# Edge phase: PSUM banks reallocated between the MLP and the folded window sums, deeper one-hot buffering, and a reordered tensor-engine step

A Trainium2 kernel in raw Bass, reviewed for correctness before it was run.

## The reference

~~~python
import numpy as np
import jax
import jax.numpy as jnp
def _softmax(x, axis=-1):
    return jax.nn.softmax(x, axis=axis)
def _gelu(x):
    return jax.nn.gelu(x, approximate=True)
def _silu(x):
    return jax.nn.silu(x)
def _sigmoid(x):
    return jax.nn.sigmoid(x)
def _layernorm(x, axis=-1, eps=1e-05):
    m = jnp.mean(x, axis=axis, keepdims=True)
    v = jnp.var(x, axis=axis, keepdims=True)
    return (x - m) / jnp.sqrt(v + eps)
def _scatter_add(tgt, idx, src, axis=0):
    return tgt.at[idx].add(src)
def _segment_sum(src, seg, n):
    return jax.ops.segment_sum(src, seg, n)
kernel_name = 'mk_gnn_resnorm_d1_gnn_r8_10d2af'
def setup_inputs(seed: int=0):
    np.random.seed(seed)
    _w = jnp.asarray
    def _rec_inputs():
        import jax
        import jax.numpy as jnp
        _gk = jax.random.key(seed)
        x = -0.0003713 + 1 * jax.random.normal(jax.random.fold_in(_gk, 1), (6250, 256), jnp.float32)
        _s = jax.random.randint(jax.random.fold_in(_gk, 2), (100000,), 0, 6250, jnp.int32)
        _d = jax.random.randint(jax.random.fold_in(_gk, 3), (100000,), 0, 6250, jnp.int32)
        _loop = jnp.arange(6250, dtype=jnp.int32)
        src = jnp.concatenate([_s, _d, _loop])
        dst = jnp.concatenate([_d, _s, _loop])
        _o = jnp.argsort(dst, stable=True)
        src = src[_o]
        dst = dst[_o]
        edge_attr_16 = -0.000153872 + 1.00011 * jax.random.normal(jax.random.fold_in(_gk, 11), (206250, 16), jnp.float32)
        edge_attr_4 = 0.0007022 + 0.999661 * jax.random.normal(jax.random.fold_in(_gk, 12), (206250, 4), jnp.float32)
        return (x, src, dst, edge_attr_16, edge_attr_4)
    x, src, dst, edge_attr_16, edge_attr_4 = _rec_inputs()
    def _L0_gnn_setup():
        import jax, jax.numpy as jnp
        import numpy as np
        N, E, C, R, HID = (6250, 62500, 64, 16, 64)
        key = jax.random.key(seed)
        ks = jax.random.split(key, 24)
        g = lambda k, shape, s=1.0: jax.random.normal(k, shape, dtype=jnp.float32) * s
        cs = C ** (-0.5)
        inp = {'h': g(ks[0], (N, 4 * C)), 'edge_index': jax.random.randint(ks[1], (2, E), 0, N), 'edge_sh': g(ks[2], (E, 4)), 'edge_rbf': g(ks[3], (E, R)), 'W_up0': g(ks[4], (C, C), cs), 'W_up1': g(ks[5], (C, C), cs), 'M1': g(ks[6], (R, HID), R ** (-0.5)), 'M2': g(ks[7], (HID, HID), HID ** (-0.5)), 'M3': g(ks[8], (HID, HID), HID ** (-0.5)), 'M4': g(ks[9], (HID, 4 * C), HID ** (-0.5)), 'W_lin0': g(ks[10], (C, C), cs), 'W_lin1': g(ks[11], (C, C), cs), 'Wsc0': g(ks[12], (C, C), cs), 'Wsc1': g(ks[13], (C, C), cs), 'Wc0': g(ks[14], (C, 5)), 'Wc1': g(ks[15], (C, 4)), 'WB0': g(ks[16], (C, C), cs), 'WB1': g(ks[17], (C, C), cs), 'gamma0': jnp.ones((C,), jnp.float32), 'beta0': jnp.zeros((C,), jnp.float32), 'gamma1': jnp.ones((C,), jnp.float32)}
        return inp
    _L0_gnn_all = _L0_gnn_setup()
    _L0_gnn_in = {k: v for k, v in _L0_gnn_all.items() if k in ('W_up0', 'W_up1', 'M1', 'M2', 'M3', 'M4', 'W_lin0', 'W_lin1', 'Wsc0', 'Wsc1', 'Wc0', 'Wc1', 'WB0', 'WB1', 'gamma0', 'beta0', 'gamma1')}
    del _L0_gnn_all
    return {'x': x, 'src': src, 'dst': dst, 'edge_attr_16': edge_attr_16, 'edge_attr_4': edge_attr_4, 'L0_gnn_W_up0': _L0_gnn_in['W_up0'], 'L0_gnn_W_up1': _L0_gnn_in['W_up1'], 'L0_gnn_M1': _L0_gnn_in['M1'], 'L0_gnn_M2': _L0_gnn_in['M2'], 'L0_gnn_M3': _L0_gnn_in['M3'], 'L0_gnn_M4': _L0_gnn_in['M4'], 'L0_gnn_W_lin0': _L0_gnn_in['W_lin0'], 'L0_gnn_W_lin1': _L0_gnn_in['W_lin1'], 'L0_gnn_Wsc0': _L0_gnn_in['Wsc0'], 'L0_gnn_Wsc1': _L0_gnn_in['Wsc1'], 'L0_gnn_Wc0': _L0_gnn_in['Wc0'], 'L0_gnn_Wc1': _L0_gnn_in['Wc1'], 'L0_gnn_WB0': _L0_gnn_in['WB0'], 'L0_gnn_WB1': _L0_gnn_in['WB1'], 'L0_gnn_gamma0': _L0_gnn_in['gamma0'], 'L0_gnn_beta0': _L0_gnn_in['beta0'], 'L0_gnn_gamma1': _L0_gnn_in['gamma1']}
def reference(x, src, dst, edge_attr_16, edge_attr_4, L0_gnn_W_up0, L0_gnn_W_up1, L0_gnn_M1, L0_gnn_M2, L0_gnn_M3, L0_gnn_M4, L0_gnn_W_lin0, L0_gnn_W_lin1, L0_gnn_Wsc0, L0_gnn_Wsc1, L0_gnn_Wc0, L0_gnn_Wc1, L0_gnn_WB0, L0_gnn_WB1, L0_gnn_gamma0, L0_gnn_beta0, L0_gnn_gamma1):
    import jax
    import jax.numpy as jnp
    def _L0_gnn_ref(h, edge_index, edge_sh, edge_rbf, W_up0, W_up1, M1, M2, M3, M4, W_lin0, W_lin1, Wsc0, Wsc1, Wc0, Wc1, WB0, WB1, gamma0, beta0, gamma1):
        import jax, jax.numpy as jnp
        import numpy as np
        N, E, C, R, HID = (6250, 62500, 64, 16, 64)
        n = h.shape[0]
        h0 = h[:, :C]
        h1 = h[:, C:].reshape(n, C, 3)
        up0 = h0 @ W_up0
        up1 = jnp.einsum('ncx,cd->ndx', h1, W_up1)
        r = jax.nn.silu(edge_rbf @ M1)
        r = jax.nn.silu(r @ M2)
        r = jax.nn.silu(r @ M3)
        tpw = (r @ M4).reshape(-1, 4, C)
        snd, rcv = (edge_index[0], edge_index[1])
        x0 = up0[snd]
        x1 = up1[snd]
        sh0 = edge_sh[:, 0]
        sh1 = edge_sh[:, 1:]
        inv3 = 1.0 / jnp.sqrt(jnp.float32(3.0))
        m0e = tpw[:, 0] * x0 * sh0[:, None] + tpw[:, 3] * jnp.einsum('ecx,ex->ec', x1, sh1) * inv3
        m1e = tpw[:, 1][:, :, None] * x0[:, :, None] * sh1[:, None, :] + tpw[:, 2][:, :, None] * x1 * sh0[:, None, None]
        msg0 = jax.ops.segment_sum(m0e, rcv, num_segments=n)
        msg1 = jax.ops.segment_sum(m1e, rcv, num_segments=n)
        A0 = msg0 @ W_lin0
        A1 = jnp.einsum('ncx,cd->ndx', msg1, W_lin1)
        sc0 = h0 @ Wsc0
        sc1 = jnp.einsum('ncx,cd->ndx', h1, Wsc1)
        vv = jnp.sum(A1 * A1, -1)
        B0 = Wc0[:, 0] * A0 + Wc0[:, 1] * A0 * A0 + Wc0[:, 2] * vv + Wc0[:, 3] * A0 ** 3 + Wc0[:, 4] * A0 * vv
        B1 = (Wc1[:, 0] + Wc1[:, 1] * A0 + Wc1[:, 2] * A0 * A0 + Wc1[:, 3] * vv)[..., None] * A1
        o0 = B0 @ WB0 + sc0
        o1 = jnp.einsum('ncx,cd->ndx', B1, WB1) + sc1
        eps = jnp.float32(1e-05)
        mu = jnp.mean(o0, 0)
        xc = o0 - mu
        var = jnp.mean(xc * xc, 0)
        n0 = xc * jax.lax.rsqrt(var + eps) * gamma0 + beta0
        nrm1 = jnp.mean(jnp.sum(o1 * o1, -1) / 3.0, 0)
        n1 = o1 * (jax.lax.rsqrt(nrm1 + eps) * gamma1)[None, :, None]
        return jnp.concatenate([n0, n1.reshape(n, 3 * C)], -1)
    edge_index = jnp.stack([src, dst])
    x = _layernorm(x + _L0_gnn_ref(x, edge_index, edge_attr_4, edge_attr_16, L0_gnn_W_up0, L0_gnn_W_up1, L0_gnn_M1, L0_gnn_M2, L0_gnn_M3, L0_gnn_M4, L0_gnn_W_lin0, L0_gnn_W_lin1, L0_gnn_Wsc0, L0_gnn_Wsc1, L0_gnn_Wc0, L0_gnn_Wc1, L0_gnn_WB0, L0_gnn_WB1, L0_gnn_gamma0, L0_gnn_beta0, L0_gnn_gamma1), axis=-1)
    return x
_drawn_inputs = setup_inputs
def setup_inputs(seed=0):
    import zlib
    import numpy as np
    out = dict(_drawn_inputs(seed))
    spreads = {'L0_gnn_gamma0': (1.0, 0.2), 'L0_gnn_beta0': (0.0, 0.1), 'L0_gnn_gamma1': (1.0, 0.2)}
    factors = {'L0_gnn_Wsc0': 3.198}
    for name, (base, spread) in spreads.items():
        noise = np.random.default_rng([zlib.crc32(name.encode()), seed]).standard_normal(out[name].shape)
        drawn = base * np.exp(spread * noise) if base else spread * noise
        out[name] = jnp.asarray(drawn.astype(out[name].dtype))
    for name, factor in factors.items():
        out[name] = (out[name] * factor).astype(out[name].dtype)
    return out
~~~

## The kernel before

This version passed the check below.

Parts that the change does not touch are left out, as marked.

~~~python
from contextlib import ExitStack
import concourse.bass as bass
from concourse import mybir
P = 128
C = 64
COMP = 4
F = COMP * C
R = 16
N = 6250
E = 206250
G = 4
U = 4
W = 32
SETCOLS = G // 2 * P
GROUPS = -(-E // (U * G * P)) * U
TILES = GROUPS * G
HALF = -(-N // (2 * P)) * P
NODES = 2 * HALF
CH = 320
CHUNKS = HALF // CH
UPT = 5
UPCHUNKS = NODES // (UPT * P)
NTILES = HALF // P
ACCW = NODES + W
EPS = 1e-5
TBLOCK = 101
assert HALF % CH == 0 and CHUNKS % 2 == 0 and UPCHUNKS % 2 == 0 and GROUPS % TBLOCK == 0
LAST_FULL = (N - HALF) // P
LAST_ROWS = N - HALF - LAST_FULL * P
# ... lines 30 to 35 left out
ALU = mybir.AluOpType
ACT = mybir.ActivationFunctionType
X = mybir.AxisListType.X
def first(step, count=1):
    return isinstance(step, int) and step < count
def following(i, b, count=1):
    return (i, b + count) if b + count < U else (i + 1, b + count - U)
def preceding(i, b, count=1):
    return (i, b - count) if b >= count else (i - 1, b - count + U)
SCHEDULE = (
    ((0, 0, 0), (1, 0, 1), (0, 1, 2), (1, 1, 3), (0, 2, 2), (1, 2, 3), (0, 3, 2), (1, 3, 3)),
# ... lines 47 to 49 left out
STARTS = SCHEDULE[0][:4]
STOPS = SCHEDULE[1][-4:]
def build(nc, x_pairs, x_sets, src, dst, sh, rbf, w, out):
    up_table = nc.dram_tensor("up_table", (NODES, F), f32, kind="Internal").ap()
    with ExitStack() as whole:
        def sb(name, shape, dt=f32, ctx=whole):
            return ctx.enter_context(nc.sbuf_tensor(name, shape, dt))
        def sem(name):
            return whole.enter_context(nc.semaphore(name))
# ... lines 59 to 77 left out
def load_weights(nc, w, wts, m1d, m4, wc0, wc1, gamma0, beta0, gamma1, ident, pair, fold, eps, acc, sem):
# ... lines 79 to 85 left out
    with nc.sbuf_tensor("m4_whole", [P, F], f32) as m4_whole, nc.Block() as block:
# ... lines 87 to 118 left out
        def _(sp):
            sp.wait_ge(cleared, 2)
            for tile, a, b in ((UP_A, "W_up0", "W_up1"), (UP_B, "W_up1", "W_up1"), (M2D, "M2", "M2"),
                               (M3D, "M3", "M3"), (WB0D, "WB0", "WB0"), (WB1D, "WB1", "WB1"),
                               (SC0D, "Wsc0", "Wsc0"), (SC1D, "Wsc1", "Wsc1")):
                put(sp, wts[lo, tile, lo], w[a])
                put(sp, wts[hi, tile, hi], w[b])
            put(sp, m1d[0:R, lo], w["M1"])
            put(sp, m1d[R:2 * R, hi], w["M1"])
# ... lines 128 to 146 left out
def project_nodes(nc, x_pairs, wts, up_table, sem):
    loaded = [sem(f"x_loaded{b}") for b in range(2)]
    stored = [sem(f"up_stored{b}") for b in range(2)]
    product = sem("up_product")
    moved = sem("up_moved")
    with ExitStack() as ctx:
        xin = ctx.enter_context(nc.sbuf_tensor("xin", [P, 2, 2, UPT * P], f32))
        up_out = ctx.enter_context(nc.sbuf_tensor("up_out", [P, 2, UPT, F], f32))
        up_ps = ctx.enter_context(nc.psum_tensor("up_ps", [P, 2, UPT + 1, F], f32))
# ... lines 156 to 158 left out
        def _(sp):
            def load(i, b):
                if not first(i):
                    sp.wait_ge(product, i * 2 + b - 1)
                sp.dma_start(xin[:, b, :, :], x_pairs[:, :, bass.ds((i * 2 + b) * (UPT * P), UPT * P)])\
# ... lines 164 to 166 left out
            with sp.Fori(1, UPCHUNKS // 2) as i:
                for b in range(2):
                    load(i, b)
        @block.tensor
        def _(pe):
            def multiply(i, b):
                pe.wait_ge(loaded[b], i * 16 + 16)
                if not first(i):
                    pe.wait_ge(moved, i * 2 + b - 1)
                for t in range(UPT):
                    nc.tensor.matmul(up_ps[:, b, t, 0:P], xin[:, b, 0, t * P:(t + 1) * P],
                                     wts[:, UP_A, :], start=True, stop=True)
                    last = nc.tensor.matmul(up_ps[:, b, t, P:2 * P], xin[:, b, 1, t * P:(t + 1) * P],
                                            wts[:, UP_B, :], start=True, stop=True)
                last.then_inc(product, 1)
            for b in range(2):
                multiply(0, b)
# ... lines 184 to 187 left out
        def _(dve):
            def step(i):
                for b in range(2):
                    if not first(i):
                        dve.wait_ge(stored[b], i * 16)
                    dve.wait_ge(product, i * 2 + b + 1)
                    nc.vector.tensor_copy(up_out[:, b, :, :], up_ps[:, b, 0:UPT, :]).then_inc(moved, 1)
            step(0)
            with dve.Fori(1, UPCHUNKS // 2) as i:
                step(i)
        @block.scalar
        def _(act):
            def step(i):
                for b in range(2):
                    act.wait_ge(moved, i * 2 + b + 1)
                    act.dma_start(rows[:, bass.ds((i * 2 + b) * UPT, UPT), :], up_out[:, b, :, :])\
                       .then_inc(stored[b], 16)
# ... lines 205 to 209 left out
def edge_phase(nc, ctx, src, dst, sh, rbf, up_table, m1d, m4, wts, ident, fold, acc, sem):
    def sb(name, shape, dt=f32):
        return ctx.enter_context(nc.sbuf_tensor(name, shape, dt))
    src_all = sb("src_all", [P, TILES], u32)
    rel = sb("rel", [P, TILES])
    sh_all = sb("sh_all", [P, TILES, COMP])
    start_row = sb("start_row", [1, GROUPS], i32)
    passes = sb("passes", [1, 1], i32)
    columns = sb("columns", [P, W])
    window_prelude(nc, src, dst, sh, src_all, rel, sh_all, start_row, passes, columns, ident, sem)
    idx = sb("idx", [P, U, G], u32)
    rbf_t = sb("rbf_t", [2 * R, 2, SETCOLS])
    hid = sb("hid", [P, 2, SETCOLS])
    whole = sb("whole", [C, 2, 2, SETCOLS])
    parts = sb("parts", [P, 2, 2, SETCOLS], f32r)
    xg = sb("xg", [P, U, G, F])
    prod = sb("prod", [P, 2, G, 8, C])
    onehot = sb("onehot", [P, 2, G, W])
    shot = sb("shot", [P, 2, G, COMP, W])
    quarters = sb("quarters", [P, 2, F])
    mlp_ps = ctx.enter_context(nc.psum_tensor("mlp_ps", [P, 512], f32))
    radial_ps = ctx.enter_context(nc.psum_tensor("radial_ps", [P, 2, G, F], f32))
    sum_ps = ctx.enter_context(nc.psum_tensor("sum_ps", [P, 2, 512], f32))
    fold_ps = ctx.enter_context(nc.psum_tensor("fold_ps", [P, 2, 256], f32))
    rbf_loaded = [sem(f"rbf_loaded{b}") for b in range(2)]
    gathered = [sem(f"gathered{b}") for b in range(U)]
    idx_staged = sem("idx_staged")
    gather_gate = sem("gather_gate")
    mlp_product = sem("mlp_product")
    mlp_active = sem("mlp_active")
    split = sem("split")
    radial_ready = sem("radial_ready")
    onehot_made = sem("onehot_made")
    shot_made = sem("shot_made")
    prod_ready = sem("prod_ready")
    summed = sem("summed")
    moved = sem("moved")
    folded = sem("folded")
    added = sem("added")
    per_pass = [*rbf_loaded, idx_staged, gather_gate, mlp_product, mlp_active, split, radial_ready,
                onehot_made, shot_made, prod_ready, summed, moved, folded, added]
    n_passes = nc.values_load(passes[0:1, 0:1], min_val=1, max_val=N // W + 1)
    with nc.Fori(0, n_passes) as k:
        earlier = k * (16 * G * (GROUPS // U))
        with nc.Block() as block:
            @block.sync
            def _(sp):
                def load(i, b):
                    g = i * U + b
                    if not first(g, 2):
                        sp.wait_ge(mlp_product, (g - 2) * 3 + 1)
                    sp.dma_start(rbf_t[:, b % 2, :], rbf[bass.ds(g, 1), :, :].rearrange("a r c -> r (a c)"))\
                      .then_inc(rbf_loaded[b % 2], 16)
                for b in range(U):
                    load(0, b)
                with sp.Fori(1, GROUPS // U) as i:
                    for b in range(U):
                        load(i, b)
            @block.scalar
            def _(act):
                def stage(i, b):
                    nc.scalar.copy(idx[:, b, :], src_all[:, bass.ds((i * U + b) * G, G)]).then_inc(idx_staged, 1)
                def hidden(i, b, layer):
                    act.wait_ge(mlp_product, (i * U + b) * 3 + layer + 1)
                    if layer < 2:
                        nc.scalar.activation(hid[:, layer, :], mlp_ps[:, 0:SETCOLS], ACT.Silu)\
                          .then_inc(mlp_active, 1)
                        return
                    for s in range(2):
                        pre = mlp_ps[s * C:(s + 1) * C, 0:SETCOLS]
                        nc.scalar.activation(parts[0:C, b % 2, s, :], pre, ACT.Silu)
                        last = nc.scalar.activation(whole[:, b % 2, s, :], pre, ACT.Silu)
                    last.then_inc(mlp_active, 1)
                def move(i, b):
                    g = i * U + b
                    act.wait_ge(summed, g + 1)
                    if not first(g, 2):
                        act.wait_ge(folded, g - 1)
                    nc.scalar.activation(quarters[:, b % 2, :], sum_ps[:, b % 2, 0:F], ACT.Identity)\
                      .then_inc(moved, 1)
                def step(i, b, to_stage=True, to_hide=True):
                    if to_hide:
                        for layer in range(2):
                            hidden(*following(i, b, 2), layer)
                    if to_stage:
                        act.wait_ge(gathered[b], earlier + (i + 1) * (16 * G))
                        stage(i + 1, b)
                    if to_hide:
                        hidden(*following(i, b, 2), 2)
                    if not first(i * U + b):
                        move(*preceding(i, b))
                for b in range(U):
                    stage(0, b)
                for b in range(2):
                    for layer in range(3):
                        hidden(0, b, layer)
                for b in range(U):
                    step(0, b)
# ... lines 308 to 314 left out
            def _(pool):
# ... lines 316 to 324 left out
                with pool.Fori(1, GROUPS // U) as i:
                    for b in range(U):
                        pool.wait_ge(prod_ready, i * U + b - U + 1)
                        pool.wait_ge(idx_staged, i * U + b + 1)
                        pool.sem_inc(gather_gate, 1)
                        gather(b)
            @block.vector
            def _(dve):
                def low_parts(i, b):
                    dve.wait_ge(mlp_active, (i * U + b) * 3 + 3)
                    nc.vector.tensor_tensor(parts[C:P, b % 2], whole[:, b % 2], parts[0:C, b % 2].bitcast(f32),
                                            ALU.subtract).then_inc(split, 1)
                def onehots(i, b):
                    g = i * U + b
                    if not first(g, 2):
                        dve.wait_ge(shot_made, g - 1)
                    nc.vector.tensor_tensor(
                        onehot[:, b % 2, :, :], columns[:, :].unsqueeze(1).broadcast_to([P, G, W]),
                        rel[:, bass.ds(g * G, G)].unsqueeze(2).broadcast_to([P, G, W]), ALU.is_equal)\
                      .then_inc(onehot_made, 1)
                def harmonics(i, b):
                    g = i * U + b
                    dve.wait_ge(onehot_made, g + 1)
                    if not first(g, 2):
                        dve.wait_ge(summed, g - 1)
                    nc.vector.tensor_tensor(
                        shot[:, b % 2, :, :, :], onehot[:, b % 2, :, :].unsqueeze(2).broadcast_to([P, G, COMP, W]),
                        sh_all[:, bass.ds(g * G, G), :].unsqueeze(3).broadcast_to([P, G, COMP, W]), ALU.mult)\
                      .then_inc(shot_made, 1)
                def products(i, b):
                    dve.wait_ge(radial_ready, i * U + b + 1)
                    dve.wait_ge(gathered[b], earlier + (i + 1) * (16 * G))
                    rad, rows, o = radial_ps[:, b % 2], xg[:, b], prod[:, b % 2]
                    vector_rows = rows[:, :, C:F].rearrange("p t (s c) -> p t s c", c=C)
                    nc.vector.tensor_tensor(
                        o[:, :, 0:5:4, :], rad[:, :, 0:2 * C].rearrange("p t (s c) -> p t s c", c=C),
                        rows[:, :, 0:C].unsqueeze(2).broadcast_to([P, G, 2, C]), ALU.mult)
                    nc.vector.tensor_tensor(
                        o[:, :, 1:4, :], rad[:, :, 2 * C:3 * C].unsqueeze(2).broadcast_to([P, G, 3, C]),
                        vector_rows, ALU.mult)
                    nc.vector.tensor_tensor(
                        o[:, :, 5:8, :], rad[:, :, 3 * C:F].unsqueeze(2).broadcast_to([P, G, 3, C]),
                        vector_rows, ALU.mult).then_inc(prod_ready, 1)
                def add(i, b):
                    g = i * U + b
                    start = dve.value_load(start_row[0:1, bass.ds(g, 1)], min_val=0, max_val=N)
                    dve.wait_ge(folded, g + 1)
                    if not first(g):
                        dve.wait_ge(added, g)
                    window = acc[:, :, bass.ds(start, W)]
                    nc.vector.tensor_tensor(window, fold_ps[:, :, 0:W], window, ALU.add).then_inc(added, 1)
                def step(i, b, last=False):
                    harmonics(i, b)
                    if not last:
                        low_parts(*following(i, b))
                    products(i, b)
                    if not last:
                        onehots(*following(i, b))
                    if not first(i * U + b, 2):
                        add(*preceding(i, b, 2))
                low_parts(0, 0)
                onehots(0, 0)
                for b in range(U):
                    step(0, b)
                with dve.Fori(1, GROUPS // U - 1) as i:
                    for b in range(U):
                        step(i, b)
                for b in range(U):
                    step(GROUPS // U - 1, b, last=b == U - 1)
                for b in range(U - 2, U):
                    add(GROUPS // U - 1, b)
            @block.tensor
            def _(pe):
                def layer(i, b, n):
                    g = i * U + b
                    if n == 0:
                        pe.wait_ge(rbf_loaded[b % 2], i * (8 * U) + (b // 2 + 1) * 16)
                    if n or not first(g):
                        pe.wait_ge(mlp_active, g * 3 + n)
                    weight = (m1d[:, :], wts[:, M2D, :], wts[:, M3D, :])[n]
                    data = (rbf_t[:, b % 2, :], hid[:, 0, :], hid[:, 1, :])[n]
                    nc.tensor.matmul(mlp_ps[:, 0:SETCOLS], weight, data, start=True, stop=True)\
                      .then_inc(mlp_product, 1)
                def radial(i, b, s):
                    g = i * U + b
                    if s == 0:
                        pe.wait_ge(split, g + 1)
                        if not first(g, 2):
                            pe.wait_ge(prod_ready, g - 1)
                    for t in range(s * G // 2, (s + 1) * G // 2):
                        c = t % (G // 2)
                        for n in range(2):
                            last = nc.tensor.matmul(radial_ps[:, b % 2, t, :],
                                                    parts[:, b % 2, s, c * P:(c + 1) * P], m4[n][:, :],
                                                    start=n == 0, stop=n == 1)
                    if s == 1:
                        last.then_inc(radial_ready, 1)
                def segment_sum(i, b, part):
                    g = i * U + b
                    if part == 0:
                        pe.wait_ge(prod_ready, g + 1)
                        if not first(g, 2):
                            pe.wait_ge(moved, g - 1)
                    for tile, harmonic, quarter in SCHEDULE[part]:
                        o = sum_ps[quarter * W:(quarter + 1) * W, b % 2, 0:F]
                        terms = prod[:, b % 2, tile]
                        if harmonic == 0:
                            terms = terms[:, 0:4, :]
                        else:
                            o = o.rearrange("n (s c) -> n s c", c=C)[:, 0:harmonic + 1:harmonic, :]
                            terms = terms[:, 4 + harmonic:3:-harmonic, :]
                        last = nc.tensor.matmul(o, shot[:, b % 2, tile, harmonic, :], terms,
                                                start=(tile, harmonic, quarter) in STARTS,
                                                stop=(tile, harmonic, quarter) in STOPS, skip_group_check=True)
                    if part == 1:
                        last.then_inc(summed, 1)
                def folding(i, b):
                    g = i * U + b
                    pe.wait_ge(moved, g + 1)
                    if not first(g):
                        pe.wait_ge(added, g)
                    for h in range(2):
                        last = nc.tensor.matmul(fold_ps[:, h, 0:W], quarters[:, b % 2, h * P:(h + 1) * P],
                                                fold[:, :], start=True, stop=True)
                    last.then_inc(folded, 1)
                def step(i, b, last=False):
                    g = i * U + b
                    radial(i, b, 0)
                    for n in range(3):
                        if not last:
                            layer(*following(i, b, 2), n)
                        if n == 0:
                            radial(i, b, 1)
                            if not first(g, 2):
                                folding(*preceding(i, b, 2))
                        if n and not first(g):
                            segment_sum(*preceding(i, b), n - 1)
                for b in range(2):
                    for n in range(3):
                        layer(0, b, n)
                for b in range(U):
                    step(0, b)
                with pe.Fori(1, GROUPS // U - 1) as i:
                    for b in range(U):
                        step(i, b)
                for b in range(U):
                    step(GROUPS // U - 1, b, last=b >= U - 2)
                for part in range(2):
                    segment_sum(GROUPS // U - 1, U - 1, part)
                for b in range(U - 2, U):
                    folding(GROUPS // U - 1, b)
        for s in [*per_pass]:
            nc.gpsimd.sem_clear(s)
        with nc.Block() as block:
            @block.vector
            def _(dve):
                nc.vector.tensor_scalar(rel[:, :], rel[:, :], float(-W), None, ALU.add)
                nc.vector.tensor_scalar(start_row[:, :], start_row[:, :], float(W), float(N), ALU.add, ALU.min)
def window_prelude(nc, src, dst, sh, src_all, rel, sh_all, start_row, passes, columns, ident, sem):
    loaded = sem("dst_loaded")
# ... lines 485 to 488 left out
    with ExitStack() as ctx:
        dst_i = ctx.enter_context(nc.sbuf_tensor("dst_i", [P, TILES], i32))
        iota_i = ctx.enter_context(nc.sbuf_tensor("iota_i", [P, W], i32))
        low = ctx.enter_context(nc.sbuf_tensor("low", [P, GROUPS], f32))
        low_t = ctx.enter_context(nc.sbuf_tensor("low_t", [TBLOCK, 1], f32))
        low_b = ctx.enter_context(nc.sbuf_tensor("low_b", [TBLOCK, blocks, P], f32))
        start = ctx.enter_context(nc.sbuf_tensor("start", [P, GROUPS], f32))
        high = ctx.enter_context(nc.sbuf_tensor("high", [P, 1], f32))
        high_1 = ctx.enter_context(nc.sbuf_tensor("high_1", [1, 2], f32))
        high_i = ctx.enter_context(nc.sbuf_tensor("high_i", [1, 2], i32))
        ps = ctx.enter_context(nc.psum_tensor("window_ps", [P, 5, 512], f32))
# ... lines 500 to 507 left out
        def _(pool):
            nc.gpsimd.iota(iota_i[:, :], pattern=[[1, W]], base=0, channel_multiplier=0).then_inc(iota_made, 1)
        @block.tensor
        def _(pe):
            pe.wait_ge(done, 2)
            for k in range(blocks):
                last = nc.tensor.transpose(ps[0:TBLOCK, k, 0:P], low[:, k * TBLOCK:(k + 1) * TBLOCK], ident[:, :])
            last.then_inc(transposed, 1)
            pe.wait_ge(done, 2 + 2 * blocks)
            for k in range(blocks):
                last = nc.tensor.matmul(ps[:, 4, k * TBLOCK:(k + 1) * TBLOCK], low_b[:, k, :],
                                        ident[0:TBLOCK, 0:TBLOCK], start=True, stop=True)
            last.then_inc(transposed, 1)
            pe.wait_ge(done, 2 + 2 * blocks + 4)
            nc.tensor.transpose(ps[0:1, 0, 0:P], high[:, 0:1], ident[:, :]).then_inc(transposed, 1)
        @block.vector
        def _(dve):
# ... lines 525 to 535 left out
            for k in range(blocks):
                step(nc.vector.tensor_reduce(low_t[:, :], ps[0:TBLOCK, k, 0:P], X, ALU.min))
                step(nc.vector.tensor_copy(low_b[:, k, :], low_t[:, :].broadcast_to([TBLOCK, P])))
            dve.wait_ge(transposed, 2)
            step(nc.vector.tensor_copy(start[:, :], ps[:, 4, 0:GROUPS]))
            step(nc.vector.tensor_copy(start_row[:, :], start[0:1, :]))
            rel3 = rel[:, :].rearrange("p (g t) -> p g t", t=G)
            step(nc.vector.tensor_tensor(rel3, rel3, start[:, :].unsqueeze(2).broadcast_to([P, GROUPS, G]),
                                         ALU.subtract))
            step(nc.vector.tensor_reduce(high[:, :], rel[:, :], X, ALU.max))
# ... lines 546 to 548 left out
            step(nc.vector.tensor_scalar(high_i[:, 1:2], high_i[:, 0:1], W.bit_length() - 1, None,
                                         ALU.arith_shift_right))
            step(nc.vector.tensor_scalar(passes[:, :], high_i[:, 1:2], 1.0, None, ALU.add))
def node_phase(nc, ctx, x_sets, wts, wc0, wc1, gamma0, beta0, gamma1, ident, pair, eps, acc, out, sem):
    def sb(name, shape, dt=f32):
        return ctx.enter_context(nc.sbuf_tensor(name, shape, dt))
    x_all = sb("x_all", [P, COMP, HALF])
    o_all = sb("o_all", [P, COMP, HALF])
    sums = sb("sums", [P, 2, CHUNKS])
    tot = sb("tot", [P, 4])
# ... lines 559 to 563 left out
def dense_phase(nc, x_sets, wts, wc0, wc1, x_all, o_all, sums, acc, x_loaded, sem):
# ... lines 565 to 572 left out
    with ExitStack() as ctx:
        def sb(name, shape):
            return ctx.enter_context(nc.sbuf_tensor(name, shape, f32))
        sq = sb("sq", [P, COMP, CH])
        line = sb("line", [P, 2, CH])
        vv = sb("vv", [P, CH])
        q = sb("q", [P, 2, CH])
        basis = sb("basis", [P, COMP, CH])
        junk = sb("junk", [P, 3, CH])
        a_ps = ctx.enter_context(nc.psum_tensor("a_ps", [P, COMP, 512], f32))
        o_ps = ctx.enter_context(nc.psum_tensor("o_ps", [P, COMP, 512], f32))
        block = ctx.enter_context(nc.Block())
        @block.sync
        def _(sp):
            for k in range(COMP):
                sp.dma_start(x_all[:, k, :], x_sets[:, k, :]).then_inc(x_loaded, 16)
        @block.tensor
        def _(pe):
            pe.wait_ge(x_loaded, 16 * COMP)
            def step(j):
                if not first(j):
                    pe.wait_ge(a_read, j * 2)
                for k in range(COMP):
                    wa, wb = ((LIN0_A, LIN0_B), (LIN1HI_A, LIN1HI_B), (LIN1LO_A, LIN1LO_B),
                              (LIN1HI_A, LIN1HI_B))[k]
                    slot = k // 2
                    nc.tensor.matmul(a_ps[:, k, 0:CH], wts[:, wa, :], acc[:, slot, bass.ds(j * CH, CH)],
                                     start=True, stop=False)
                    last = nc.tensor.matmul(a_ps[:, k, 0:CH], wts[:, wb, :],
                                            acc[:, slot, bass.ds(j * CH + HALF, CH)], start=False, stop=True)
                last.then_inc(a_ready, 1)
                if not first(j):
                    pe.wait_ge(o_moved, j)
                for k in range(COMP):
                    nc.tensor.matmul(o_ps[:, k, 0:CH], wts[:, SC1D if k else SC0D, :],
                                     x_all[:, k, bass.ds(j * CH, CH)], start=True, stop=False)
                pe.wait_ge(b_ready, j + 1)
                for k in range(COMP):
                    last = nc.tensor.matmul(o_ps[:, k, 0:CH], wts[:, WB1D if k else WB0D, :], basis[:, k, :],
                                            start=False, stop=True)
                last.then_inc(o_ready, 1)
            step(0)
            with pe.Fori(1, CHUNKS) as j:
                step(j)
        @block.scalar
        def _(act):
            def step(j):
                act.wait_ge(a_ready, j + 1)
                if not first(j):
                    act.wait_ge(b_ready, j)
                nc.scalar.activation(sq[:, :, :], a_ps[:, :, 0:CH], ACT.Square).then_inc(squares, 1)
# ... lines 624 to 628 left out
                nc.scalar.activation(o_all[:, 0, bass.ds(j * CH, CH)], o_ps[:, 0, 0:CH], ACT.Identity,
                                     accum_out=sums[:, 0, bass.ds(j, 1)])
                nc.scalar.activation(o_all[:, 1:COMP, bass.ds(j * CH, CH)], o_ps[:, 1:COMP, 0:CH], ACT.Identity)
                if not first(j):
                    act.wait_ge(o_moved, j)
                nc.scalar.activation(junk[:, :, :], o_ps[:, 1:COMP, 0:CH], ACT.Square,
                                     accum_out=sums[:, 1, bass.ds(j, 1)]).then_inc(o_moved, 1)
            step(0)
# ... lines 637 to 639 left out
        def _(dve):
            def step(j):
                dve.wait_ge(squares, j + 1)
                nc.vector.tensor_tensor(vv[:, :], sq[:, 1, :], sq[:, 2, :], ALU.add).then_inc(poly, 1)
                dve.wait_ge(poly, j * 5 + 1)
                nc.vector.tensor_tensor(vv[:, :], vv[:, :], sq[:, 3, :], ALU.add).then_inc(poly, 1)
                dve.wait_ge(a_read, j * 2 + 1)
                if not first(j):
                    dve.wait_ge(o_ready, j)
                nc.vector.scalar_tensor_tensor(q[:, 0, :], sq[:, 0, :], wc0[:, 3:4], line[:, 0, :], ALU.mult, ALU.add)
                nc.vector.scalar_tensor_tensor(q[:, 1, :], sq[:, 0, :], wc1[:, 2:3], line[:, 1, :], ALU.mult, ALU.add)\
                  .then_inc(poly, 1)
                dve.wait_ge(poly, j * 5 + 3)
                nc.vector.scalar_tensor_tensor(q[:, 0, :], vv[:, :], wc0[:, 4:5], q[:, 0, :], ALU.mult, ALU.add)
                nc.vector.scalar_tensor_tensor(q[:, 1, :], vv[:, :], wc1[:, 3:4], q[:, 1, :], ALU.mult, ALU.add)\
                  .then_inc(poly, 1)
                dve.wait_ge(poly, j * 5 + 4)
                nc.vector.tensor_tensor(q[:, 0, :], a_ps[:, 0, 0:CH], q[:, 0, :], ALU.mult).then_inc(poly, 1)
                nc.vector.tensor_tensor(basis[:, 1:COMP, :], a_ps[:, 1:COMP, 0:CH],
                                        q[:, 1, :].unsqueeze(1).broadcast_to([P, 3, CH]), ALU.mult)\
                  .then_inc(a_read, 1)
                dve.wait_ge(poly, j * 5 + 5)
                nc.vector.scalar_tensor_tensor(basis[:, 0, :], vv[:, :], wc0[:, 2:3], q[:, 0, :], ALU.mult, ALU.add)\
                  .then_inc(b_ready, 1)
            step(0)
# ... lines 665 to 667 left out
def norm_scales(nc, gamma0, beta0, gamma1, pair, eps, o_all, sums, tot, stat, sem):
# ... lines 669 to 671 left out
    with ExitStack() as ctx:
        part = ctx.enter_context(nc.sbuf_tensor("part", [P, 4], f32))
        junk = ctx.enter_context(nc.sbuf_tensor("square_junk", [P, HALF], f32))
        ps = ctx.enter_context(nc.psum_tensor("scale_ps", [P, 512], f32))
        block = ctx.enter_context(nc.Block())
        @block.vector
        def _(dve):
            count = [0]
            def step(ins):
                count[0] += 1
                ins.then_inc(dve_step, 1)
                dve.wait_ge(dve_step, count[0])
            step(nc.vector.tensor_reduce(part[:, 0:1], sums[:, 0, :], X, ALU.add))
            step(nc.vector.tensor_reduce(part[:, 1:2], sums[:, 1, :], X, ALU.add))
            dve.wait_ge(pe_step, 1)
            step(nc.vector.tensor_scalar(stat[:, MEAN_NEG:MEAN_NEG + 1], ps[:, 0:1], -1.0 / N, None, ALU.mult))
            step(nc.vector.tensor_scalar(stat[:, T0:T0 + 1], ps[:, 1:2], 1.0 / (3 * N), EPS, ALU.mult, ALU.add))
            dve.wait_ge(pe_step, 2)
            step(nc.vector.tensor_scalar(stat[:, T1:T1 + 1], ps[:, 2:3], 1.0 / N, EPS, ALU.mult, ALU.add))
            dve.wait_ge(act_step, 3)
            step(nc.vector.reciprocal(stat[:, T2:T2 + 2], tot[:, 0:2]))
            step(nc.vector.tensor_tensor(stat[:, SCALE0:SCALE0 + 1], stat[:, T3:T3 + 1], gamma0[:, :], ALU.mult))
            step(nc.vector.tensor_tensor(stat[:, SCALE1:SCALE1 + 1], stat[:, T2:T2 + 1], gamma1[:, :], ALU.mult))
            step(nc.vector.scalar_tensor_tensor(stat[:, SHIFT0:SHIFT0 + 1], stat[:, MEAN_NEG:MEAN_NEG + 1],
                                                stat[:, SCALE0:SCALE0 + 1], beta0[:, :], ALU.mult, ALU.add))
        @block.tensor
        def _(pe):
            pe.wait_ge(dve_step, 2)
            nc.tensor.matmul(ps[:, 0:2], pair[:, :], part[:, 0:2], start=True, stop=True).then_inc(pe_step, 1)
            pe.wait_ge(act_step, 2)
            pe.wait_ge(dve_step, 4)
            nc.tensor.matmul(ps[:, 2:3], pair[:, :], part[:, 2:3], start=True, stop=True).then_inc(pe_step, 1)
        @block.scalar
        def _(act):
# ... lines 706 to 712 left out
def finish(nc, x_all, o_all, stat, ident, eps, out, sem):
# ... lines 714 to 721 left out
    with ExitStack() as ctx:
        y = ctx.enter_context(nc.sbuf_tensor("y", [P, COMP, P], f32))
        st = ctx.enter_context(nc.sbuf_tensor("st", [P, 2, 6], f32))
        mv = ctx.enter_context(nc.sbuf_tensor("mv", [P, 2, 2], f32))
        root = ctx.enter_context(nc.sbuf_tensor("root", [P, 2], f32))
        rstd = ctx.enter_context(nc.sbuf_tensor("rstd", [P, 2], f32))
        res = ctx.enter_context(nc.sbuf_tensor("res", [P, 2, F], f32))
        y_ps = ctx.enter_context(nc.psum_tensor("y_ps", [P, COMP, P], f32))
        block = ctx.enter_context(nc.Block())
        @block.vector
        def _(dve):
            def step(j):
                cols = bass.ds(j * P, P)
                nc.vector.tensor_scalar(y[:, 0, :], o_all[:, 0, cols], stat[:, SCALE0:SCALE0 + 1],
                                        stat[:, SHIFT0:SHIFT0 + 1], ALU.mult, ALU.add).then_inc(scaled, 1)
                nc.vector.scalar_tensor_tensor(y[:, 1:COMP, :], o_all[:, 1:COMP, cols], stat[:, SCALE1:SCALE1 + 1],
                                               x_all[:, 1:COMP, cols], ALU.mult, ALU.add)
                dve.wait_ge(scaled, j + 1)
                nc.vector.tensor_tensor(y[:, 0, :], y[:, 0, :], x_all[:, 0, cols], ALU.add).then_inc(y_made, 1)
                dve.wait_ge(y_turned, j + 1)
                for s in range(2):
# ... lines 743 to 750 left out
                for s in range(2):
                    if not first(j):
                        dve.wait_ge(stored[s], j * 16)
                    nc.vector.tensor_scalar(res[:, s, 0:C], y_ps[:, 0, s * C:(s + 1) * C], mv[:, s, 0:1],
                                            rstd[:, s:s + 1], ALU.subtract, ALU.mult)
                    nc.vector.tensor_scalar(res[:, s, C:F].rearrange("p (c k) -> p k c", k=3),
                                            y_ps[:, 1:COMP, s * C:(s + 1) * C], mv[:, s, 0:1],
                                            rstd[:, s:s + 1], ALU.subtract, ALU.mult).then_inc(ln_done, 1)
            step(0)
# ... lines 760 to 770 left out
        def _(pe):
            def step(j):
# ... lines 773 to 775 left out
                for k in range(COMP):
                    last = nc.tensor.transpose(y_ps[:, k, :], y[:, k, :], ident[:, :])
                last.then_inc(y_turned, 1)
            step(0)
            with pe.Fori(1, NTILES) as j:
# ... lines 781 to 797 left out
def kernel(x, src, dst, edge_attr_16, edge_attr_4, **weights):
# ... lines 799 to 823 left out
    args = {name: nc.dram_tensor(f"in_{name}", a.shape, mybir.dt.from_np(a.dtype), kind="ExternalInput").ap()
            for name, a in arrays.items()}
    out = nc.dram_tensor("out", (N, F), f32, kind="ExternalOutput").ap()
# ... lines 827 to 831 left out
~~~

## The change

The change gives the radial MLP two PSUM banks, one per group parity, so the first layer of one group no longer waits for the previous group's last activation. The bank comes from dropping `fold_ps`: folded windows now go into columns 256 to 319 of the `sum_ps` bank that held the same group's segment sums. `shot` grows to four buffers so the harmonics can run further ahead of the segment sums, and the wait protecting `prod` moves into `products`. On the tensor engine, `radial` becomes one run of eight matmuls after the next MLP layer 0, and `folding` moves behind layer 1.

~~~diff
--- before.py
+++ after.py
@@ -224,14 +224,14 @@
     parts = sb("parts", [P, 2, 2, SETCOLS], f32r)
     xg = sb("xg", [P, U, G, F])
     prod = sb("prod", [P, 2, G, 8, C])
     onehot = sb("onehot", [P, 2, G, W])
-    shot = sb("shot", [P, 2, G, COMP, W])
+    shot = sb("shot", [P, U, G, COMP, W])
     quarters = sb("quarters", [P, 2, F])
-    mlp_ps = ctx.enter_context(nc.psum_tensor("mlp_ps", [P, 512], f32))
+    mlp_ps = ctx.enter_context(nc.psum_tensor("mlp_ps", [P, 2, 512], f32))
     radial_ps = ctx.enter_context(nc.psum_tensor("radial_ps", [P, 2, G, F], f32))
     sum_ps = ctx.enter_context(nc.psum_tensor("sum_ps", [P, 2, 512], f32))
-    fold_ps = ctx.enter_context(nc.psum_tensor("fold_ps", [P, 2, 256], f32))
+    folded_ps = sum_ps[:, :, F:F + 2 * W].rearrange("p b (h w) -> p b h w", h=2)
     rbf_loaded = [sem(f"rbf_loaded{b}") for b in range(2)]
     gathered = [sem(f"gathered{b}") for b in range(U)]
     idx_staged = sem("idx_staged")
     gather_gate = sem("gather_gate")
@@ -271,13 +271,13 @@
                     nc.scalar.copy(idx[:, b, :], src_all[:, bass.ds((i * U + b) * G, G)]).then_inc(idx_staged, 1)
                 def hidden(i, b, layer):
                     act.wait_ge(mlp_product, (i * U + b) * 3 + layer + 1)
                     if layer < 2:
-                        nc.scalar.activation(hid[:, layer, :], mlp_ps[:, 0:SETCOLS], ACT.Silu)\
+                        nc.scalar.activation(hid[:, layer, :], mlp_ps[:, b % 2, 0:SETCOLS], ACT.Silu)\
                           .then_inc(mlp_active, 1)
                         return
                     for s in range(2):
-                        pre = mlp_ps[s * C:(s + 1) * C, 0:SETCOLS]
+                        pre = mlp_ps[s * C:(s + 1) * C, b % 2, 0:SETCOLS]
                         nc.scalar.activation(parts[0:C, b % 2, s, :], pre, ACT.Silu)
                         last = nc.scalar.activation(whole[:, b % 2, s, :], pre, ACT.Silu)
                     last.then_inc(mlp_active, 1)
                 def move(i, b):
@@ -344,15 +344,18 @@
                       .then_inc(onehot_made, 1)
                 def harmonics(i, b):
                     g = i * U + b
                     dve.wait_ge(onehot_made, g + 1)
-                    if not first(g, 2):
-                        dve.wait_ge(summed, g - 1)
+                    if not first(g, U):
+                        dve.wait_ge(summed, g - U + 1)
                     nc.vector.tensor_tensor(
-                        shot[:, b % 2, :, :, :], onehot[:, b % 2, :, :].unsqueeze(2).broadcast_to([P, G, COMP, W]),
+                        shot[:, b, :, :, :], onehot[:, b % 2, :, :].unsqueeze(2).broadcast_to([P, G, COMP, W]),
                         sh_all[:, bass.ds(g * G, G), :].unsqueeze(3).broadcast_to([P, G, COMP, W]), ALU.mult)\
                       .then_inc(shot_made, 1)
                 def products(i, b):
+                    g = i * U + b
+                    if not first(g, 2):
+                        dve.wait_ge(summed, g - 1)
                     dve.wait_ge(radial_ready, i * U + b + 1)
                     dve.wait_ge(gathered[b], earlier + (i + 1) * (16 * G))
                     rad, rows, o = radial_ps[:, b % 2], xg[:, b], prod[:, b % 2]
                     vector_rows = rows[:, :, C:F].rearrange("p t (s c) -> p t s c", c=C)
@@ -371,9 +374,9 @@
                     dve.wait_ge(folded, g + 1)
                     if not first(g):
                         dve.wait_ge(added, g)
                     window = acc[:, :, bass.ds(start, W)]
-                    nc.vector.tensor_tensor(window, fold_ps[:, :, 0:W], window, ALU.add).then_inc(added, 1)
+                    nc.vector.tensor_tensor(window, folded_ps[:, b % 2], window, ALU.add).then_inc(added, 1)
                 def step(i, b, last=False):
                     harmonics(i, b)
                     if not last:
                         low_parts(*following(i, b))
@@ -398,66 +401,62 @@
                 def layer(i, b, n):
                     g = i * U + b
                     if n == 0:
                         pe.wait_ge(rbf_loaded[b % 2], i * (8 * U) + (b // 2 + 1) * 16)
-                    if n or not first(g):
+                        if not first(g, 2):
+                            pe.wait_ge(mlp_active, (g - 1) * 3)
+                    else:
                         pe.wait_ge(mlp_active, g * 3 + n)
                     weight = (m1d[:, :], wts[:, M2D, :], wts[:, M3D, :])[n]
                     data = (rbf_t[:, b % 2, :], hid[:, 0, :], hid[:, 1, :])[n]
-                    nc.tensor.matmul(mlp_ps[:, 0:SETCOLS], weight, data, start=True, stop=True)\
+                    nc.tensor.matmul(mlp_ps[:, b % 2, 0:SETCOLS], weight, data, start=True, stop=True)\
                       .then_inc(mlp_product, 1)
-                def radial(i, b, s):
-                    g = i * U + b
-                    if s == 0:
-                        pe.wait_ge(split, g + 1)
-                        if not first(g, 2):
-                            pe.wait_ge(prod_ready, g - 1)
-                    for t in range(s * G // 2, (s + 1) * G // 2):
-                        c = t % (G // 2)
+                def radial(i, b):
+                    g = i * U + b
+                    pe.wait_ge(split, g + 1)
+                    if not first(g, 2):
+                        pe.wait_ge(prod_ready, g - 1)
+                    for t in range(G):
+                        s, c = divmod(t, G // 2)
                         for n in range(2):
                             last = nc.tensor.matmul(radial_ps[:, b % 2, t, :],
                                                     parts[:, b % 2, s, c * P:(c + 1) * P], m4[n][:, :],
                                                     start=n == 0, stop=n == 1)
-                    if s == 1:
-                        last.then_inc(radial_ready, 1)
+                    last.then_inc(radial_ready, 1)
                 def segment_sum(i, b, part):
                     g = i * U + b
                     if part == 0:
                         pe.wait_ge(prod_ready, g + 1)
                         if not first(g, 2):
-                            pe.wait_ge(moved, g - 1)
+                            pe.wait_ge(added, g - 1)
                     for tile, harmonic, quarter in SCHEDULE[part]:
                         o = sum_ps[quarter * W:(quarter + 1) * W, b % 2, 0:F]
                         terms = prod[:, b % 2, tile]
                         if harmonic == 0:
                             terms = terms[:, 0:4, :]
                         else:
                             o = o.rearrange("n (s c) -> n s c", c=C)[:, 0:harmonic + 1:harmonic, :]
                             terms = terms[:, 4 + harmonic:3:-harmonic, :]
-                        last = nc.tensor.matmul(o, shot[:, b % 2, tile, harmonic, :], terms,
+                        last = nc.tensor.matmul(o, shot[:, b, tile, harmonic, :], terms,
                                                 start=(tile, harmonic, quarter) in STARTS,
                                                 stop=(tile, harmonic, quarter) in STOPS, skip_group_check=True)
                     if part == 1:
                         last.then_inc(summed, 1)
                 def folding(i, b):
-                    g = i * U + b
-                    pe.wait_ge(moved, g + 1)
-                    if not first(g):
-                        pe.wait_ge(added, g)
+                    pe.wait_ge(moved, i * U + b + 1)
                     for h in range(2):
-                        last = nc.tensor.matmul(fold_ps[:, h, 0:W], quarters[:, b % 2, h * P:(h + 1) * P],
+                        last = nc.tensor.matmul(folded_ps[:, b % 2, h, :], quarters[:, b % 2, h * P:(h + 1) * P],
                                                 fold[:, :], start=True, stop=True)
                     last.then_inc(folded, 1)
                 def step(i, b, last=False):
                     g = i * U + b
-                    radial(i, b, 0)
                     for n in range(3):
                         if not last:
                             layer(*following(i, b, 2), n)
                         if n == 0:
-                            radial(i, b, 1)
-                            if not first(g, 2):
-                                folding(*preceding(i, b, 2))
+                            radial(i, b)
+                        if n == 1 and not first(g, 2):
+                            folding(*preceding(i, b, 2))
                         if n and not first(g):
                             segment_sum(*preceding(i, b), n - 1)
                 for b in range(2):
                     for n in range(3):
~~~

## The check

The check is the build for the chip, then a run in the instruction-level simulator with its race detector on. The run must end, and the outputs must be finite and agree with the reference within bounds. The ways it can end:

A. it passes
B. a data race: two accesses to the same memory (SBUF, PSUM or DRAM) that nothing orders, a PSUM bank conflict among them
C. a semaphore race: a wait that different increments can meet, or an increment or clear that is not ordered with a wait and can change what the wait sees
D. deadlock or hang: instructions wait on each other for ever, whether the build finds the cycle, the simulator stops, or the run times out
E. NaN or inf turns up in an output or on the way
F. wrong values: finite, but they differ from the reference by more than the check allows
G. a read of memory that was never written or still holds another tile's data, or an access out of bounds
H. the build refuses the kernel: no space, an operand or instruction that the hardware rules do not allow, or a check of the builder such as low-precision accumulation
I. the chip stops the program with an error

## The review, before the run

Below, g is the group number. U is even, so `b % 2` equals g % 2.

**sum_ps, now shared by segment sums and folds (riskiest).** One bank per parity serves four steps:
- PE `segment_sum(g)`.
- ACT `move(g)`, after `summed >= g+1`.
- PE `folding(g)`, after `moved >= g+1`.
- DVE `add(g)`, after `folded >= g+1`.

The next user is `segment_sum(g+2)`, which waits `pe.wait_ge(added, g - 1)` in its own numbering, so `add(g)` is finished. That also implies `move(g)` is finished. `folding` lost its own `added` wait, but `segment_sum(g)` precedes it on PE and has already seen `add(g-2)`. No two engines hold one bank at once.

**Written bits.** Each fold matmul has `start=True` over 128 partitions, so it clears the bits of the whole bank in all four quadrants (the Trainium skill, "PSUM — Partial Sum Buffer"). That would destroy a sum still open in that bank.
- In step g, PE runs `folding(g-2)` in bank g%2, then both parts of `segment_sum(g-1)` in the other bank. Only `layer(g+2, 2)` falls between the parts, and it writes `mlp_ps`.
- In the tail, `segment_sum(last)` closes before `folding(last-1)` and `folding(last)`.
- The h=1 fold clears the h=0 bits but not its data. The old `fold_ps` held both halves in one bank in the same way.

**mlp_ps.** `layer(g,0)` waits `mlp_active >= (g-1)*3`, which covers all three activations of g-2, the bank's last user. Layers 1 and 2 wait `g*3+n`. Groups 0 and 1 start on unused banks.

**hid.** `hidden(g+1,0)` waits `mlp_product >= (g+1)*3+1`. PE order puts `layer(g,1)`, the reader of `hid[:, 0]`, before that increment. Slot 1 holds likewise.

**parts and whole.** `hidden(g+2,2)` waits for `layer(g+2,2)`. In step g, `radial(g)` now sits between layers 0 and 1 of g+2, still ahead of it. `radial(g)` waited for `split`, so the DVE read of `whole` is done too.

**shot, prod, onehot.** `shot[:, b]` was last read by `segment_sum(g-4)`, and `summed >= g-U+1` covers it. `prod[b%2]` was last read by `segment_sum(g-2)`, and `products` now waits `summed >= g-1`. PE still sees `shot` through `prod_ready`, because harmonics precede products on DVE. The onehot wait is unchanged.

**Deadlock, step g.**
- - PE `layer(g+2,0)` needs the activations of g.
- `radial(g)` needs `low_parts(g)` from DVE step g-1 and `products(g-2)`.
- `folding(g-2)` needs the move in ACT step g-1.
- `segment_sum(g-1)` needs `products(g-1)` and `add(g-3)`, both in DVE step g-1. That add needs `folding(g-3)` from PE step g-1.
- DVE `products(g)` needs `radial(g)` and `segment_sum(g-2)`. `add(g-2)` needs `folding(g-2)`, which depends on nothing later in that DVE step.
- In the tail, `segment_sum(last)` needs `add(last-2)`, whose fold is in PE step `last`.

No cycle appears.

**Counts.** Per group: 3 `mlp_product`, 3 `mlp_active`, and 1 each of `summed`, `moved`, `folded`, `added`. Each has one producing engine. First real waits are 1 or more (g=2: `added >= 1`, `mlp_active >= 3`; g=4: `summed >= 1`). All are in `per_pass` and cleared after the block.

**Space.** PSUM is 4 + 8 + 4 KiB = 16 KiB per partition, all eight banks, as before. `shot` grows from 4 to 8 KiB. The edge phase is near 95 KiB, and `acc` with the weights adds roughly 65, under about 208.

**Shapes.** Columns end at 256 + 64 = 320 of 512. `folded_ps[:, b % 2]` is [P, 2, W], matching `window`, and DVE takes one PSUM input. `divmod(t, G // 2)` gives the old s and c.

**Numerics.** The terms and their accumulation order are unchanged.

Least trust: folds and sums sharing a bank, including how the group check treats an unskipped fold beside `skip_group_check` sums. The sums are closed in program order by then.

A 0.90, B 0.03, C 0.01, D 0.02, E 0.005, F 0.015, G 0.005, H 0.01, I 0.005.

Forecast: A.

## The result

The version passed the check.

## Which parts matter

Each of these was run through the same check:

- the change without its part at lines 406 to 421 (from `nc.tensor.matmul(mlp_ps[:, 0:SETCOLS], weight, data, start=True, stop=`) of the kernel before: was refused by the build ("IndexError: slice (Some(0), Some(256), None) for dimension 1 is out of range [0, 2] for [128, 2, 512] /   line 75, in build: edge_phase(nc, edges, src, dst, sh, rbf, up_table, m1d, m4, wts, ident, fold, acc, sem) /   line 399, in edge_phase: @block.tensor")

## Why

Counting groups as g = i * U + b, with U = 4, `b % 2` is the parity of g.

**Folds inside the `sum_ps` bank.** Each parity now has one bank for segment sums (columns 0 to 255) and folds (columns 256 to 319). For group g the chain is `segment_sum`, `move` after `summed`, `folding` after `moved`, then `add` after `folded`. The next user of the bank is `segment_sum(g+2)`, held by `pe.wait_ge(added, g - 1)` in its own numbering.

That wait does two jobs. It keeps PE out of the bank while DVE reads the fold. It also protects the fold columns, because `folding` no longer waits on `added` and relies on the segment sum before it on PE. Left as `moved`, `segment_sum(g+2)` could write the bank during `add(g)`, and in the tail the fold of the last group could overwrite an unread fold. In the steps, the `split` wait of the `radial` ahead of a fold already puts that fold after the add of the same parity. Not run.

**Written bits.** A `start=True` fold clears the bits of the whole bank in every quadrant it writes (the Trainium skill, "PSUM — Partial Sum Buffer"). In PE step g, `folding(*preceding(i, b, 2))` uses the bank of parity g. The two parts of `segment_sum(*preceding(i, b), n - 1)` use the other bank. The sums of g-2 closed in step g-1, so no sum is open in the bank being folded. The next sums in that bank begin with the matmuls in `STARTS`, one per quarter, which clear the bits left by the fold. A fold of the same parity between the two parts would make later terms overwrite partial sums. Not run.

**Two MLP banks.** Layer 0 waits `pe.wait_ge(mlp_active, (g - 1) * 3)`, so all activations of g-2, the bank's last user, are finished. That count was already met: `layer(g-1, 2)` waited for `(g-1)*3 + 2` earlier on PE. The parity index makes this weaker wait safe. With a single bank, layer 0 of g could overwrite the input of `hidden(g-1, 2)`. Not run.

**The left-out part.** Without the part that begins at the `mlp_ps` matmul, the build stopped with "slice (Some(0), Some(256), None) for dimension 1 is out of range [0, 2] for [128, 2, 512]". This shows that the writer's index must change with the shape. It tests no semaphore, and the build stopped before the `radial` rewrite in that part could matter.

**`shot` and `prod`.** The weaker wait `summed >= g - U + 1` goes with `shot[:, b]`, whose last reader is `segment_sum(g-4)`. With two buffers still in place, `harmonics(g)` could overwrite what `segment_sum(g-2)` reads. Not run. `prod` keeps two buffers, and `products` takes over `dve.wait_ge(summed, g - 1)`. `radial_ready` also implies this order, since `radial(g)` follows `segment_sum(g-2)` on PE. Whether the check would pass without the explicit wait is not settled.

**Progress.** In PE step g, `segment_sum(g-1)` waits for `add(g-3)`. DVE reaches that add in step g-1, after `products(g-1)`, and it needs `folding(g-3)`, which PE issued in step g-1. The holder therefore comes earlier in code order. In the tail, `segment_sum` of the last group needs the add of the group two before it. That group's fold is in the last PE step, ahead of the tail.

**Space.** PSUM is 4 + 8 + 4 = 16 KiB per partition: all eight banks, as before.

## On a chip

On a chip, two engines that meet in one bank and quadrant get an error and mostly wrong data rather than a stall (the Trainium skill, "PSUM — Partial Sum Buffer"), so the move, fold, add and sum chain must hold at real timings. The code orders it by increments attached to the producing instructions. No chip run is shown.

## The review in hindsight

The forecast of A was right. The deciding step was following one `sum_ps` bank through four owners and finding that `pe.wait_ge(added, g - 1)` closes the cycle, which also explained why `folding` could lose its own wait. Checking the parity of `folding` against the two parts of `segment_sum` closed the written-bits suspicion, and the step-by-step PE and DVE order closed the deadlock suspicion.

Two small gaps remain. The SBUF figure "`acc` with the weights adds roughly 65" is an estimate, since the allocations of `acc` and the weights are not printed. For `mlp_ps` and `prod` the review named the explicit waits as the cover, without noting that PE program order already implies both. Neither affects the outcome.

## What to carry to other kernels

When a PSUM tile moves into a bank that another result uses, list every owner of that bank in turn and check that the next writer waits for the last reader, not for an earlier step of the chain. Check also that no `start=True` matmul writes a quadrant of that bank while a sum is open in that quadrant, since it clears the bits of the whole bank in the quadrants written. When a tensor gains a buffer dimension, change every index with its shape: the run with one part left out was refused by the build for that reason.
